# A change to a kernel

A Trainium2 kernel in raw Bass. Each change is traced through the code before it is run; then its result is given, and at the end why.

## The inputs

From the reference program:

~~~python
kernel_name = 'mk_decoder_postln_d2_seqx_r4_229e72'
~~~

The reference program's inputs, by name, type and shape:

~~~text
x: float32 [4, 512, 256]
ctx_1024: float32 [4, 1601, 256]
fside_1xSxS2_0: float32 [1, 512, 1601]
mask_BxS2_if1: int32 [4, 1601]
L0_attn_theta_K: float32 [256, 256]
L0_attn_theta_V: float32 [256, 256]
L0_attn_theta_Q: float32 [256, 256]
L0_attn_W0: float32 [256, 256]
L0_attn_b0: float32 [256]
L0_xattn_W1: float32 [256, 256]
L0_xattn_b1: float32 [256]
L0_xattn_W2: float32 [256, 256]
L0_xattn_b2: float32 [256]
L0_ffn_Wr: float32 [256, 8]
L0_ffn_br: float32 [8]
L0_ffn_Wi: float32 [8, 256, 1024]
L0_ffn_bi: float32 [8, 1024]
L0_ffn_Wg: float32 [8, 256, 1024]
L0_ffn_bg: float32 [8, 1024]
L0_ffn_Wo: float32 [8, 1024, 256]
L0_ffn_bo: float32 [8, 256]
L0_ffn_gamma: float32 [8, 256]
L0_ffn_beta: float32 [8, 256]
L1_attn_w_qkv: float32 [768, 256]
L1_attn_w_out: float32 [256, 256]
L1_xattn_Wq: float32 [256, 256]
L1_xattn_bq: float32 [256]
L1_xattn_Wk: float32 [256, 256]
L1_xattn_bk: float32 [256]
L1_xattn_Wv: float32 [256, 256]
L1_xattn_bv: float32 [256]
L1_xattn_Wo: float32 [256, 256]
L1_xattn_bo: float32 [256]
L1_ffn_ln_gamma: float32 [256]
L1_ffn_ln_beta: float32 [256]
L1_ffn_fc1_q: int32 [256, 1024]
L1_ffn_fc1_scales: float32 [2, 1024]
L1_ffn_fc1_bias: float32 [1024]
L1_ffn_fc2_q: int32 [1024, 256]
L1_ffn_fc2_scales: float32 [8, 256]
L1_ffn_fc2_bias: float32 [256]
~~~

## The kernel

This version passes the check below. Parts that the changes do not touch are left out, as marked.

~~~python
import math
from contextlib import ExitStack
import numpy as np
import concourse.bass as bass
from concourse import mybir
P = 128
B, S, D = 4, 512, 256
T = B * S
NT = T // P
KD = D // P
TPB = S // P
S2 = 1601
# ... lines 13 to 26 left out
class Norm:
    def __init__(self, ctx, nc, name, X, eps, side=None):
        self.nc, self.X, self.eps = nc, X, eps
# ... lines 30 to 45 left out
    def statistics(self, dve, c, sum_ready, first=0, per=1):
        for t in range(c * TPB, (c + 1) * TPB):
            dve.wait_ge(sum_ready, first + t // per + 1)
# ... lines 49 to 57 left out
    def inverse_deviation(self, pool, c, tiles=None):
        first, end = tiles or (c * TPB, (c + 1) * TPB)
        g = slice(first, end)
        pool.wait_ge(self.mv_ready, end)
# ... lines 62 to 81 left out
    def finish(self, dve, sum_ready, first=0, out=None):
        for c in range(B + 1):
            if c < B:
                self.statistics(dve, c, sum_ready, first)
# ... lines 86 to 89 left out
        nc.tensor.matmul(bank, ident, x, start=True, stop=True)
# ... lines 91 to 105 left out
def phase_ttt(nc, ctx, dram, X, XT, ident, early):
# ... lines 107 to 126 left out
    loaded, small_loaded, x_loaded = sem("loaded"), sem("small_loaded"), sem("x_loaded")
# ... lines 128 to 163 left out
    with nc.Block() as block:
        @block.sync
        def _(sp):
# ... lines 167 to 176 left out
            sp.dma_start(ident[:], dram["identity"]).then_inc(loaded, 16)
# ... lines 178 to 185 left out
        def _(pe):
# ... lines 187 to 300 left out
            pe.wait_ge(loaded, 16)
# ... lines 302 to 514 left out
class Early:
    def __init__(self, ctx, nc, dram):
        self.nc, self.dram = nc, dram
# ... lines 518 to 526 left out
        self.loaded, self.scaled, self.high, self.low, self.stored = (sem(f"split_{n}") for n in ("loaded", "scaled", "high", "low", "stored"))
    def places(self, W1, W2T, small, W12, free):
        self.W1, self.W2T, self.W12 = W1, W2T, W12
        self.b1, self.b2, self.b12 = (small[:, i * KD:(i + 1) * KD] for i in range(3))
        self.w = free[:, 0, 0:PIECE]
        self.parts = free[:, 1, 0:PIECE].bitcast(F16).rearrange("p (a w) -> p a w", a=2)
    def sync(self, sp):
        dram = self.dram
# ... lines 535 to 541 left out
    def sync_pieces(self, sp, steps_done, steps):
        for n in range(SPLIT_FROM):
# ... lines 544 to 546 left out
            sp.dma_start(self.w, self.dram["w_experts"][e, :, q * PIECE:(q + 1) * PIECE]).then_inc(self.loaded, 16)
# ... lines 548 to 611 left out
    def piece(self, pool, n, step):
        g = self.nc.gpsimd
        if step == 0:
            pool.wait_ge(self.loaded, 16 * (n + 1))
# ... lines 616 to 624 left out
class Route:
    def __init__(self, ctx, nc, dram, XT):
        self.nc, self.dram, self.XT = nc, dram, XT
# ... lines 628 to 632 left out
        self.loaded, self.x_stored = sem("loaded"), sem("x_stored")
        self.routed, self.logits_ready, self.top_ready = sem("routed"), sem("logits_ready"), sem("top_ready")
        self.index_ready, self.index_known = sem("index_ready"), sem("index_known")
    def sync(self, sp):
        sp.dma_start(self.Wr[:], self.dram["L0_ffn_Wr"]).then_inc(self.loaded, 16)
        sp.dma_start(self.br[:], self.dram["L0_ffn_br"]).then_inc(self.loaded, 16)
        sp.dma_start(self.lanes[:], self.dram["moe_lanes"]).then_inc(self.loaded, 16)
    def tensor(self, pe, c, out, tiles=range(TPB)):
        if c == 0:
            pe.wait_ge(self.loaded, 48)
# ... lines 643 to 647 left out
    def vector(self, dve, c, out, nth=None, first=0, end=TPB):
        v, u, nth, tiles = self.nc.vector, c % 2, c if nth is None else nth, range(first, end)
        dve.wait_ge(self.routed, nth + 1)
        v.tensor_tensor(self.logits[:, u, first:end], out[:, first * E:end * E].rearrange("p (t e) -> p t e", e=E),
                        self.br[:].rearrange("p (a e) -> p a e", a=1).broadcast_to([P, end - first, E]), ALU.add).then_inc(self.logits_ready, 1)
# ... lines 653 to 655 left out
        dve.wait_ge(self.top_ready, c * TPB + end)
# ... lines 657 to 660 left out
        dve.wait_ge(self.index_ready, c * TPB + end)
        v.tensor_copy(self.index_f[:, c * TPB + first:c * TPB + end, :], self.index8[:, first:end, 0:2]).then_inc(self.index_known, 1)
class Pieces:
    def __init__(self):
        self.jobs = [("T", 0, 0), ("T", 0, 1), ("N", 0, 0), ("N", 0, 1), ("N", 0, 2)]
        self.first = len(self.jobs)
# ... lines 667 to 687 left out
def phase_cross0(nc, ctx, dram, X, XT, ident, early, route):
# ... lines 689 to 757 left out
    with nc.Block() as block:
# ... lines 759 to 915 left out
        def _(act):
# ... lines 917 to 952 left out
            def turned_last(h, n, first, end):
                r = use[("x", B - 1, h)]
                act.wait_ge(last_turned, 2 * n + h + 1)
                a(XT[:, h, (B - 1) * S + first * P:(B - 1) * S + end * P], ring[r % 3][:, first * P:end * P], ACT.Copy).then_inc(last_copied, 1)
# ... lines 957 to 1103 left out
        self.dram = dram
# ... lines 1105 to 1118 left out
def phase_moe(nc, ctx, held, dram, X, XT, ident, gathered, carried, route):
    sb = lambda n, s, dt=F32: ctx.enter_context(nc.sbuf_tensor(f"C_{n}", s, dt))
    ps = lambda n, s: ctx.enter_context(nc.psum_tensor(f"C_{n}", s, F32))
    sem = lambda n: held.enter_context(nc.semaphore(f"C_{n}"))
    sems = lambda n, k: [sem(f"{n}{i}") for i in range(k)]
    y_rows, scattered, N, target_i = carried.y_rows, carried.scattered, carried.N, carried.target_i
# ... lines 1125 to 1131 left out
    top8, index_f, share = route.top8, route.index_f, carried.share
    chosen, mask = sb("chosen", [P, 2, E, NT]), sb("mask", [P, E, NT], F16)
    upto, before = sb("upto", [P, E * NT]), sb("before", [P, E * NT])
# ... lines 1135 to 1181 left out
    with nc.Block(no_gpsimd_drain=True) as block:
        @block.sync
        def _(sp):
# ... lines 1185 to 1200 left out
            carried.load_weights(sp)
        @block.tensor
        def _(pe):
# ... lines 1204 to 1227 left out
            def first(s, j):
# ... lines 1229 to 1255 left out
            for s in range(TILES + 1):
                at = round_x_after(s)
                if s < TILES:
                    for j in range(at):
                        first(s, j)
                if s >= 1:
                    second(s - 1, 0)
                if s < TILES:
                    first(s, at)
# ... lines 1265 to 1268 left out
                if s < TILES:
                    for j in range(at + 1, NF):
                        first(s, j)
# ... lines 1272 to 1549 left out
class HeadPlaces:
    def __init__(self, ctx, nc, name, n_keys, extra, causal, qd, kd, mask_rows, consts, loaded, early, stored):
        self.loaded, self.early, self.stored = loaded, early, stored
        slots = len(loaded)
# ... lines 1554 to 1575 left out
    def load_pair(self, eng, g, a):
        slot, landed = g % self.slots, self.loaded[g % self.slots]
# ... lines 1578 to 1583 left out
class Heads:
    def __init__(self, ctx, nc, name, n_keys, places, V, ATT, idents, tri, ahead, behind, order, start=None):
        self.nc, self.n_keys, self.causal, self.start = nc, n_keys, places.causal, start
        self.places, self.KS, self.QS, self.slots, self.R = places, places.KS, places.QS, places.slots, places.R
        self.V, self.ATT, self.tri, self.ahead, self.behind = V, ATT, tri, ahead, behind
        self.ident, self.ident_half, self.ident_score = idents
# ... lines 1590 to 1599 left out
        held = lambda kinds: sum(kind in kinds for kind in self.order)
        assert (held("SB"), held("MB"), held("V"), held("R"), held("T")) == (self.n_ops, self.n_max, self.L, 1, 1)
# ... lines 1602 to 1702 left out
    def maxima_of(self, pe, n, m):
        g, i, p, qt, c = self.max_parts(m)
        slot = g % self.slots
        if i == 0:
            pe.wait_ge(self.places.loaded[slot], self.turn_of(g) * self.places.loads)
# ... lines 1708 to 1735 left out
    def scores_of(self, pe, s):
        g, first, w = self.op_parts(s)
        slot = g % self.slots
        if first == 0:
# ... lines 1740 to 1742 left out
        for i in range(first, first + w):
# ... lines 1744 to 1750 left out
    def bias_scores(self, pe, s):
        g, first, w = self.op_parts(s)
        for i in range(first, first + w):
# ... lines 1754 to 1805 left out
        before = self.tiles_before(g, i + w - 1)
# ... lines 1807 to 1842 left out
    def divide(self, dve, n, g):
# ... lines 1844 to 1848 left out
        v.tensor_tensor(self.ATT[:, :, g * STRIPS * DH:(g + 1) * STRIPS * DH].rearrange("p t (u d) -> p t u d", d=DH), token[:, :, :, 0:DH],
# ... lines 1850 to 1863 left out
class OutProjection:
    def __init__(self, ctx, nc, name, X, XT, ATT, ident, WoT, bias, side=None):
        self.nc, self.X, self.XT, self.ATT, self.ident, self.WoT, self.bias, self.name = nc, X, XT, ATT, ident, WoT, bias, name
# ... lines 1867 to 1869 left out
        self.loaded, self.turned, self.copied = sem("loaded"), sem("turned"), sem("copied")
# ... lines 1871 to 1880 left out
    def sync(self, sp):
        sp.dma_start(self.W[:], self.WoT.rearrange("(k p) d -> p k d", p=P)).then_inc(self.loaded, 16)
        if self.bias is not None:
            bo, bv = self.bias
            sp.dma_start(self.bo[:], bo.partition_broadcast(P)).then_inc(self.loaded, 16)
            sp.dma_start(self.bv[:], bv).then_inc(self.loaded, 16)
    def attended(self, pe, c):
        for h in range(KD):
            self.attended_half(pe, c, h)
    def attended_half(self, pe, c, h):
        if c >= 1:
            pe.wait_ge(self.copied, KD * (c - 1) + h + 1)
        for t in range(TPB):
            last = self.nc.tensor.transpose(self.turn_ps[h][:, t * P:(t + 1) * P], self.ATT[:, t, c * D + h * P:c * D + (h + 1) * P], self.ident[:])
        last.then_inc(self.turned, 1)
    def shift(self, pe):
        pe.wait_ge(self.loaded, self.need)
# ... lines 1898 to 1900 left out
    def project(self, pe, c):
        pe.wait_ge(self.copied, KD * (c + 1))
        if c == 0:
            pe.wait_ge(self.loaded, self.need)
# ... lines 1905 to 1916 left out
    def tensor(self, pe):
        self.attended(pe, 0)
        for c in range(B):
            if c + 1 < B:
                self.attended(pe, c + 1)
# ... lines 1922 to 1959 left out
class FeedForwardWeights:
    def __init__(self, ctx, nc, dram, XT, dst, loaded, stored):
        self.nc, self.dst, self.loaded, self.stored = nc, dst, loaded, stored
# ... lines 1963 to 1967 left out
    def load(self, pool, i):
# ... lines 1969 to 1972 left out
        pool.dma_start(self.q.bitcast(I32).rearrange("p (k f) -> p k f", f=width), q.rearrange("(k p) f -> p k f", p=P)).then_inc(self.loaded, 16)
        pool.dma_start(self.w.rearrange("p (k f) -> p k f", f=width), scales.partition_broadcast(P)).then_inc(self.loaded, 16)
    def split(self, pool, i):
        g = self.nc.gpsimd
        pool.wait_ge(self.loaded, 32 * (i + 1))
# ... lines 1978 to 1998 left out
START_ITEMS = (("shift",), ("attended", 0, 0), ("attended", 0, 1), ("attended", 1, 0), ("project", 0), ("attended", 1, 1), ("project", 1),
               ("attended", 2, 0), ("project", 2), ("attended", 2, 1), ("project", 3), ("project", 4), ("project", 5), ("turn", 0), ("turn", 1))
START_AFTER = 3
class LastStart:
    def __init__(self, ctx, nc, dram, X, XT, ATT, ident, weights):
        sb = lambda n, s, dt=F32: ctx.enter_context(nc.sbuf_tensor(f"F_{n}", s, dt, side="right"))
        sem = lambda n: ctx.enter_context(nc.semaphore(f"F_{n}"))
        self.nc, self.dram, self.X, self.XT, self.ATT, self.ident, self.weights = nc, dram, X, XT, ATT, ident, weights
        self.after = OutProjection(ctx, nc, "Eo", X, XT, ATT, ident, dram["cross_WoT"], (dram["bo"], dram["bv"]), "right")
# ... lines 2008 to 2014 left out
        self.after.turn_ps = [banks[0][:, h, :] for h in range(KD)]
        self.after.out_ps = [banks[1][:, i, :].rearrange("p (q d) -> p q d", d=D) for i in range(2)]
    def normed_tile(self, t):
        c = t // TPB
        return self.ATT[:, t % TPB, c * D:(c + 1) * D]
# ... lines 2020 to 2035 left out
    def tensor(self, pe, item):
# ... lines 2037 to 2039 left out
        if kind == "attended":
# ... lines 2041 to 2046 left out
        if kind == "turn":
            pe.wait_ge(self.after.copied, KD * (B - 1))
            self.turn_half(pe, 0, at[0])
    def banks_free(self, pe):
        pe.wait_ge(self.after.sum_ready, (B - 1) * TPB // 2)
        pe.wait_ge(self.copied, KD)
    def again(self, dve, c):
        self.after.norm.normalize(dve, c)
        self.norm_in.statistics(dve, c, self.after.norm.normed)
    def normed_again(self, dve, c):
        dve.wait_ge(self.norm_in.rstd_ready, c + 1)
        dve.wait_ge(self.after.turned, KD * (c + 1))
        for t in range(c * TPB, (c + 1) * TPB):
            self.nc.vector.tensor_scalar(self.normed_tile(t), self.X[:, t, :], self.norm_in.mv[:, t, 0:1], self.norm_in.rstd[:, t:t + 1],
                                         ALU.subtract, ALU.mult).then_inc(self.norm_in.normed, 1)
    def vector(self, dve, item):
        v, after = self.nc.vector, self.after
        kind, *at = item
        if kind == "shift":
            after.shifted(dve)
            dve.wait_ge(self.weights.low, 2)
            dve.wait_ge(self.scale_loaded, 32)
        if kind == "attended":
            c, h = at
            dve.wait_ge(after.turned, KD * c + h + 1)
            v.tensor_copy(self.XT[:, h, c * S:(c + 1) * S], after.turn_ps[h]).then_inc(after.copied, 1)
        if kind == "project":
            j = at[0]
            after.add_pair(dve, j)
            if j == 1:
                after.norm.statistics(dve, 0, after.sum_ready, per=2)
            if j == 2:
                self.again(dve, 0)
            if j == 3:
                after.norm.statistics(dve, 1, after.sum_ready, per=2)
            if j == 4:
                self.normed_again(dve, 0)
            if j == 5:
                self.again(dve, 1)
                after.norm.statistics(dve, 2, after.sum_ready, per=2)
        if kind == "turn":
            h = at[0]
            dve.wait_ge(self.turned, h + 1)
            v.tensor_scalar(self.HT[:, 0, h, :], after.turn_ps[h], self.gamma[:, h:h + 1], self.beta[:, h:h + 1], ALU.mult, ALU.add).then_inc(self.copied, 1)
            if h == KD - 1:
                dve.wait_ge(self.copied, KD)
                v.tensor_copy(self.HT_parts[:, 0, 0], self.HT[:, 0]).then_inc(self.ht_high, 1)
    def low(self, pool, c):
        pool.wait_ge(self.ht_high, c + 1)
        self.nc.gpsimd.tensor_tensor(self.HT_parts[:, c, 1], self.HT[:, c % 2], self.HT_parts[:, c, 0], ALU.subtract).then_inc(self.ht_low, 1)
    def pool(self, pool):
        after, norm_in = self.after, self.norm_in
        after.norm.setup(pool)
        norm_in.setup(pool)
        for c in range(B - 1):
            after.base(pool, c)
        after.norm.inverse_deviation(pool, 0)
        norm_in.inverse_deviation(pool, 0)
        after.norm.inverse_deviation(pool, 1)
        after.base(pool, B - 1)
        norm_in.inverse_deviation(pool, 1)
# ... lines 2108 to 2114 stand in the diff
            if heads.start is not None:
                heads.places.all_stored(sp)
                heads.start.sync(sp)
            heads.sync(sp)
        @block.gpsimd
        def _(pool):
            heads.places.all_stored(pool)
            for g in range(GROUPS):
                if g >= heads.places.early:
                    heads.load(pool, g)
                if beside is not None:
# ... lines 2126 to 2131 stand in the diff
        @block.scalar
        def _(act):
            heads.places.all_stored(act)
            heads.scalar(act)
        @block.vector
# ... lines 2137 to 2143 stand in the diff
    w, tri, share = carried.w, carried.tri, carried.share
    stored = [ctx.enter_context(nc.semaphore(f"D_stored{n}")) for n in range(SPLIT_SLOTS)]
    places = HeadPlaces(ctx, nc, "Dh", S, CAUSAL, True, qd, kd, None, (dram["self_k_rows"], dram["self_q_rows"]), loaded, 4,
                        [(stored[n], 32 * B) for n in range(SPLIT_SLOTS)])
    with ExitStack() as own:
        sb = lambda n, s, dt=F32: own.enter_context(nc.sbuf_tensor(f"D_{n}", s, dt))
        sem = lambda n: own.enter_context(nc.semaphore(f"D_{n}"))
        sems = lambda n, k: [sem(f"{n}{i}") for i in range(k)]
        Y = sb("Y", [P, B, 2, TPB, D])
        w_high, w_low = (sb(n, [P, KD, 3 * D], F16) for n in ("w_high", "w_low"))
        x_high, x_low = (sb(n, [P, KD, T], F16) for n in ("x_high", "x_low"))
        parts = sb("parts", [P, SPLIT_SLOTS, PARTS, S], F16)
        banks = [own.enter_context(nc.psum_tensor(f"D_bank{i}", [P, S], F32)) for i in range(SPLIT_SLOTS)]
        v_ps = [own.enter_context(nc.psum_tensor(f"D_v{i}", [P, D], F32)) for i in range(2)]
        turn_ps = [own.enter_context(nc.psum_tensor(f"D_turn{i}", [P, S], F32)) for i in range(KD)]
        norm = Norm(own, nc, "D_norm", X, LN_EPS)
        ones_ready, cast_ready = sem("ones_ready"), sem("cast_ready")
        w_high_ready, w_low_ready, x_low_ready = sem("w_high_ready"), sem("w_low_ready"), sem("x_low_ready")
        y_loaded, mixed, sum_ready, turned, copied = sems("y_loaded", B), sem("mixed"), sem("sum_ready"), sem("turned"), sem("copied")
        product, high_ready, low_ready = (sems(n, SPLIT_SLOTS) for n in ("product", "high_ready", "low_ready"))
        first_loaded = sems("first_loaded", TPB)
        v_product, v_copied = sem("v_product"), sem("v_copied")
        items = [(which, hf) for hf in range(KD) for which in range(2)]
        factor = (0.25 * SCALE / W_SCALE, SCALE / W_SCALE)
        terms = [(k, a, x) for k in range(KD) for a, x in ((w_high, x_high), (w_high, x_low), (w_low, x_high))]
        with nc.Block(no_gpsimd_drain=True) as block:
            @block.sync
            def _(sp):
                carried.all_scattered(sp)
                for t in range(TPB):
                    for k in range(2):
                        sp.dma_start(Y[:, 0, k, t, :], carried.y_rows[(k * NT + t) * P:(k * NT + t + 1) * P]).then_inc(first_loaded[t], 16)
                for b in range(1, B):
                    for k in range(2):
                        rows = carried.y_rows[(k * NT + b * TPB) * P:(k * NT + (b + 1) * TPB) * P]
                        sp.dma_start(Y[:, b, k], rows.rearrange("(t p) d -> p t d", p=P)).then_inc(y_loaded[b], 16)
                places.load_consts(sp)
                for b in range(B):
                    for n, (which, hf) in enumerate(items):
                        u = slice(b * H + hf * (H // KD), b * H + (hf + 1) * (H // KD))
                        dst, both, again = ((qd, slice(1, 3), 0), (kd, slice(0, 2), 2))[which]
                        sp.wait_ge(low_ready[n], b + 1)
                        sp.dma_start(dst[both, u].rearrange("g u d s -> (u d) g s"), parts[:, n]).then_inc(stored[n], 16)
                        sp.dma_start(dst[again, u].rearrange("u d s -> (u d) s"), parts[:, n, 0, :]).then_inc(stored[n], 16)
            @block.tensor
            def _(pe):
                mm = nc.tensor.matmul
                def value(t):
                    if t >= 2:
                        pe.wait_ge(v_copied, t - 1)
                    for i, (k, a, x) in enumerate(terms):
                        last = mm(v_ps[t % 2][:], x[:, k, t * P:(t + 1) * P], a[:, k, 2 * D:3 * D], start=(i == 0), stop=(i == len(terms) - 1))
                    last.then_inc(v_product, 1)
                def half(b, n):
                    which, hf = items[n]
                    if b >= 1:
                        pe.wait_ge(low_ready[n], b)
                    for i, (k, a, x) in enumerate(terms):
                        last = mm(banks[n][:], a[:, k, which * D + hf * P:which * D + (hf + 1) * P], x[:, k, b * S:(b + 1) * S],
                                  start=(i == 0), stop=(i == len(terms) - 1))
                    last.then_inc(product[n], 1)
# ... lines 2205 to 2208 left out
                pe.wait_ge(carried.w_loaded, 32)
# ... lines 2210 to 2220 left out
            def _(act):
# ... lines 2222 to 2232 left out
                act.wait_ge(carried.w_loaded, 32)
# ... lines 2234 to 2241 left out
                            copy_turned(nc, act, x_high, turn_ps, b + 1, turned, copied)
            @block.gpsimd
            def _(pool):
                norm.setup(pool)
                nc.gpsimd.memset(V[:], 1.0).then_inc(ones_ready, 1)
                for b in range(B - 1):
                    norm.inverse_deviation(pool, b)
                for n in range(SPLIT_SLOTS):
                    pool.wait_ge(stored[n], 32)
                for g in range(places.slots):
                    for a in range(2):
                        places.load_pair(pool, g, a)
                    if g == 0:
                        norm.inverse_deviation(pool, B - 1)
            @block.vector
            def _(dve):
                v = nc.vector
                def mix(b, k):
                    if b:
                        dve.wait_ge(y_loaded[b], 32)
                    for t in range(b * TPB, (b + 1) * TPB):
                        if b == 0 and k == 0:
                            dve.wait_ge(first_loaded[t], 32)
                        if k == 1:
                            dve.wait_ge(mixed, t + 1)
                        v.scalar_tensor_tensor(X[:, t, :], Y[:, b, k, t % TPB, :], share[:, k, t:t + 1], X[:, t, :],
                                               ALU.mult, ALU.add).then_inc((mixed, sum_ready)[k], 1)
                def low(b, n):
                    dve.wait_ge(high_ready[n], b + 1)
                    v.scalar_tensor_tensor(parts[:, n, 1, :], banks[n][:], factor[items[n][0]], parts[:, n, 0, :],
                                           ALU.mult, ALU.subtract).then_inc(low_ready[n], 1)
                def rest_x(b):
                    for h in range(KD):
                        at = slice(b * S, (b + 1) * S)
                        dve.wait_ge(copied, KD * b + h + 1)
                        v.tensor_tensor(x_low[:, h, at], turn_ps[h][:], x_high[:, h, at], ALU.subtract).then_inc(x_low_ready, 1)
                v.tensor_copy(ident_half[:], ident[:]).then_inc(cast_ready, 1)
                v.tensor_scalar(ident_score[:], ident[:], SCORE, None, ALU.mult).then_inc(cast_ready, 1)
                dve.wait_ge(w_high_ready, 1)
                v.scalar_tensor_tensor(w_low[:], w[:], W_SCALE, w_high[:], ALU.mult, ALU.subtract).then_inc(w_low_ready, 1)
                mix(0, 0)
                mix(0, 1)
                norm.statistics(dve, 0, sum_ready)
                norm.normalize(dve, 0)
                mix(1, 0)
                rest_x(0)
                mix(1, 1)
                norm.statistics(dve, 1, sum_ready)
                for b in range(B):
                    low(b, 0)
                    if b + 1 < B:
                        norm.normalize(dve, b + 1)
                    low(b, 1)
                    if b + 2 < B:
                        mix(b + 2, 0)
                    low(b, 2)
                    if b + 2 < B:
                        mix(b + 2, 1)
                    if b + 1 < B:
                        rest_x(b + 1)
                    if b + 2 < B:
# ... lines 2303 to 2308 stand in the diff
def phase_cross1(nc, ctx, last, dram, X, XT, ident, ATT, weight_parts, loaded, weights_moved):
    qd = nc.dram_tensor("E_qd", (2 * 3, UNITS, DH // 2, S), F16, kind="Internal").ap()
    kd = nc.dram_tensor("E_kd", (2 * 3, UNITS, DH // 2, S2), F16, kind="Internal").ap()
    mask_rows = nc.dram_tensor("E_mask_rows", (B, 1, 2, S2), F16, kind="Internal").ap()
    V = ctx.enter_context(nc.sbuf_tensor("E_V", [P, NK2, UNITS * VW], F32))
    ident_half = ctx.enter_context(nc.sbuf_tensor("E_ident_half", [P, P], F16))
    KC = S2 // KEY_CHUNK
    starts, widths = zip(*[chunk_at(c) for c in range(KC)])
    CW = widths[-1]
    KEYS = B * KC
    RING = KC
    items = [(b, c) for b in range(B) for c in range(KC)]
    for b, place in enumerate(QUERY_PLACES):
        items.insert(place, (b, None))
    ITEMS = len(items)
    key_at = [p for p, (_, c) in enumerate(items) if c is not None]
    row_stored, *stored = ([ctx.enter_context(nc.semaphore(f"E_{n}{i}")) for i in range(2)] for n in ("row_stored", "stored0_", "stored1_"))
    places = HeadPlaces(ctx, nc, "Eh", S2, 1, False, qd, kd, mask_rows, (dram["cross_k_rows"], dram["cross_q_rows"]), loaded, 1,
                        [(row_stored[i], 16 * (KEYS // 2)) for i in range(2)] + [(stored[i][m], 16 * (ITEMS // 2)) for i in range(2) for m in range(2)])
    tiles = [list(range(3 * c, 3 * c + 3)) for c in range(KC)]
    tiles[-1] = list(range(3 * (KC - 1), NK2))
    value_ops = [(b, c, kts) for b in range(B) for c in range(KC)
                 for kts in [tiles[c][0:2]] + [[kt] for kt in tiles[c][2:]]]
    ops_of = [[i for i, (b, c, _) in enumerate(value_ops) if b * KC + c == n] for n in range(KEYS)]
    with ExitStack() as own:
        sb = lambda n, s, dt=F32: own.enter_context(nc.sbuf_tensor(f"E_{n}", s, dt))
        sem = lambda n: own.enter_context(nc.semaphore(f"E_{n}"))
        sems = lambda n, k: [sem(f"{n}{i}") for i in range(k)]
        wq, w_parts = sb("wq", [P, KD, D]), sb("w_parts", [P, 2, 2, KD, D], F16)
        bq, bk = (sb(n, [P, 2]) for n in ("bq", "bk"))
        rotary = sb("rotary", [P, 4, S2])
        mask = sb("mask", [P, S2], I32)
        keep = sb("keep", [P, 2, CW], BF16)
        halves = sb("halves", [P, 2 * KD * S2], F16)
        mask_row = sb("mask_row", [1, 2, CW], F16)
        t, other = sb("t", [P, 2, 2, S]), sb("other", [P, 2, S])
        parts = sb("parts", [P, 2, PARTS, 2, S], F16)
        staged = t[:].rearrange("p a m s -> p (a m) s")
        pair_ps = [own.enter_context(nc.psum_tensor(f"E_pair{i}", [P, 2, S], F32)) for i in range(2)]
        after = OutProjection(own, nc, "Do", X, XT, ATT, ident, dram["self_WoT"], None)
        after.make_banks(own)
        v_ps = after.out_ps
        wk_loaded, wv_loaded, wq_loaded, turn_loaded = sem("wk_loaded"), sem("wv_loaded"), sem("wq_loaded"), sems("turn_loaded", KC)
        w_scaled, w_high, w_low, bias_scaled = (sem(n) for n in ("w_scaled", "w_high", "w_low", "bias_scaled"))
        ctx_loaded, mask_loaded = sems("ctx_loaded", RING), sems("mask_loaded", RING)
        bias_loaded = sem("bias_loaded")
        product, rotated, summed, kept, high_ready, low_ready = (sem(n) for n in ("product", "rotated", "summed", "kept", "high_ready", "low_ready"))
        keep_ready, row_ready = sem("keep_ready"), sem("row_ready")
        v_product, v_copied, chunk_read = sem("v_product"), sem("v_copied"), sem("chunk_read")
        ones_ready, cast_ready = sem("ones_ready"), sem("cast_ready")
        def part_of(p):
            b, c = items[p]
            if c is None:
                return b, None, 0, S
            return b, b * KC + c, starts[c], widths[c]
        def chunk(n, a, k, first, end):
            _, _, c0, w = part_of(key_at[n])
            return halves[:, 2 * KD * c0:2 * KD * (c0 + w)].rearrange("p (a k w) -> p a k w", a=2, w=w)[:, a, k, first:end]
        def first_sync(sp):
            def load_context(n):
                b, _, c0, w = part_of(key_at[n])
                if n >= RING:
# ... lines 2371 to 2392 left out
            def store(p):
# ... lines 2394 to 2398 left out
                dst, first, last = (qd, slice(2, 6), slice(0, 2)) if n is None else (kd, slice(0, 4), slice(4, 6))
                u = slice(b * H, (b + 1) * H)
                sp.dma_start(dst[first, u, :, c0:c0 + w].rearrange("g u d s -> (u d) g s"),
# ... lines 2402 to 2516 left out
                pool.wait_ge(high_ready, n + 1)
                tt(parts[:, n % 2, 1, :, 0:w], t[:, n % 2, :, 0:w], parts[:, n % 2, 0, :, 0:w], ALU.subtract).then_inc(low_ready, 1)
            def first_loads(a):
                for i in range(2):
                    pool.wait_ge(row_stored[i], 16 * (KC // 2))
                    for m in range(2):
                        pool.wait_ge(stored[i][m], 16 * len(range(i, QUERY_PLACES[0] + 1, 2)))
                places.load_pair(pool, 0, a)
            for n in range(ITEMS):
                pool.wait_ge(kept, n + 1)
                lower(n)
                if n - QUERY_PLACES[0] - 2 in (0, 1):
                    first_loads(n - QUERY_PLACES[0] - 2)
        def first_vector(dve):
            v = nc.vector
            v.tensor_copy(ident_half[:], ident[:]).then_inc(cast_ready, 1)
            after.vector(dve)
            def keep_of(n):
                _, _, c0, w = part_of(key_at[n])
                dve.wait_ge(mask_loaded[n % RING], 16 * (n // RING + 1))
                if n >= 2:
                    dve.wait_ge(kept, key_at[n - 2] + 1)
                    dve.wait_ge(row_ready, n - 1)
                v.tensor_scalar(keep[:, n % 2, 0:w], mask[:, c0:c0 + w], 0.0, SCALE, ALU.not_equal, ALU.mult).then_inc(keep_ready, 1)
            for n in range(ITEMS):
                b, kn, c0, w = part_of(n)
                bias = bq if kn is None else bk
                if kn is not None:
                    keep_of(kn)
                    if kn < KC:
                        dve.wait_ge(turn_loaded[kn], 16)
                    if kn == 0:
                        dve.wait_ge(bias_loaded, 16)
                        v.tensor_scalar(bk[:], bk[:], E_SCALE, None, ALU.mult).then_inc(bias_scaled, 1)
                        dve.wait_ge(bias_scaled, 1)
                elif b == 0:
                    dve.wait_ge(wq_loaded, 32)
                    v.tensor_scalar(bq[:], bq[:], E_SCALE * E_QUERY, None, ALU.mult).then_inc(bias_scaled, 1)
                    dve.wait_ge(bias_scaled, 2)
                dve.wait_ge(product, n + 1)
                if n >= 2:
                    dve.wait_ge(low_ready, n - 1)
                if n >= 1:
                    dve.wait_ge(summed, n)
                for m in range(2):
                    v.scalar_tensor_tensor(t[:, n % 2, m, 0:w], pair_ps[n % 2][:, m, 0:w], bias[:, m:m + 1],
                                           rotary[:, 2 * m, c0:c0 + w], ALU.add, ALU.mult)
                    last = v.scalar_tensor_tensor(other[:, m, 0:w], pair_ps[n % 2][:, 1 - m, 0:w], bias[:, 1 - m:2 - m],
                                                  rotary[:, 2 * m + 1, c0:c0 + w], ALU.add, ALU.mult)
                last.then_inc(rotated, 1)
                dve.wait_ge(rotated, n + 1)
                v.tensor_tensor(t[:, n % 2, :, 0:w], t[:, n % 2, :, 0:w], other[:, :, 0:w], ALU.add).then_inc(summed, 1)
                dve.wait_ge(summed, n + 1)
                if kn is None:
                    dve.sem_inc(kept, 1)
                else:
                    v.tensor_tensor(t[:, n % 2, :, 0:w], t[:, n % 2, :, 0:w], keep[:, kn % 2:kn % 2 + 1, 0:w].broadcast_to([P, 2, w]),
                                    ALU.mult).then_inc(kept, 1)
    with ExitStack() as own:
        beside = FeedForwardWeights(last, nc, dram, XT, weight_parts, *weights_moved)
        start = LastStart(last, nc, dram, X, XT, ATT, ident, beside)
        heads = Heads(own, nc, "Eh", S2, places, V, ATT, (ident, ident_half, None), None, 6, 2,
# ... lines 2579 to 2584 stand in the diff
                first_sync(sp)
                sp.wait_ge(low_ready, ITEMS)
                sp.wait_ge(v_copied, len(value_ops))
                places.all_stored(sp)
                start.sync(sp)
                heads.sync(sp)
            @block.gpsimd
            def _(pool):
                first_gpsimd(pool)
                places.all_stored(pool)
                for g in range(GROUPS):
# ... lines 2596 to 2601 stand in the diff
                first_tensor(pe)
                pe.wait_ge(rotated, ITEMS)
                pe.wait_ge(v_copied, len(value_ops))
                heads.tensor(pe)
            @block.scalar
            def _(act):
                first_scalar(act)
                act.wait_ge(low_ready, ITEMS)
                places.all_stored(act)
                heads.scalar(act)
                start.warm_up(act)
            @block.vector
            def _(dve):
                first_vector(dve)
                dve.wait_ge(v_copied, len(value_ops))
                heads.vector(dve)
    return start
RING = 8
STORES = [(c * TPB, (c + 1) * TPB) for c in range(B - 1)] + [(NT - TPB, NT - 1), (NT - 1, NT)]
def phase_last(nc, ctx, dram, X, XT, ident, ATT, weight_parts, out, start):
    sb = lambda n, s, dt=F32: ctx.enter_context(nc.sbuf_tensor(f"F_{n}", s, dt))
    ps = lambda n, s: ctx.enter_context(nc.psum_tensor(f"F_{n}", s, F32))
    sem = lambda n: ctx.enter_context(nc.semaphore(f"F_{n}"))
    w2_parts = sb("w2_parts", [P, 2, NF, D], F16)
    sig = sb("sig", [P, 2, S])
    hidden, hidden_parts = sb("hidden", [P, 4, S]), sb("hidden_parts", [P, 2, RING, S], F16)
    b1, b2, small_loaded = start.b1, start.b2, start.small_loaded
    after, norm_in, gamma, beta, HT, HT_parts = start.after, start.norm_in, start.gamma, start.beta, start.HT, start.HT_parts
    w1_parts = start.weights.parts
    turn_ps = after.turn_ps = [ps(f"turn{h}", [P, S])[:] for h in range(KD)]
    after.out_ps = [bank.rearrange("p (q d) -> p q d", d=D) for bank in turn_ps]
    y1_ps = [ps(f"y1_{i}", [P, S]) for i in range(2)]
    y2_ps = [ps(f"y2_{t}", [P, S]) for t in range(TPB)]
    norm_out = Norm(ctx, nc, "F_out", X, LN_EPS)
    w_loaded, narrowed = sem("w_loaded"), sem("narrowed")
    turned, copied, ht_high, ht_low = start.turned, start.copied, start.ht_high, start.ht_low
    y1_ready, sig_ready, hidden_ready, hidden_high, hidden_low = (sem(n) for n in ("y1_ready", "sig_ready", "hidden_ready", "hidden_high", "hidden_low"))
    y2_ready, sum_ready, base_ready, half_b2, stored = sem("y2_ready"), sem("sum_ready"), sem("base_ready"), sem("half_b2"), sem("stored")
    with nc.Block() as block:
        @block.sync
        def _(sp):
            sp.dma_start(w2_parts[:].rearrange("p a k d -> p a (k d)"), weight_parts).then_inc(w_loaded, 16)
            for first, end in STORES:
                sp.wait_ge(norm_out.normed, end)
                sp.dma_start(out[first * P:end * P, :].rearrange("(t p) d -> p t d", p=P), X[:, first:end, :]).then_inc(stored, 16)
            sp.wait_ge(stored, 16 * len(STORES))
        @block.tensor
        def _(pe):
            mm = nc.tensor.matmul
            def turn(c):
                for h in range(KD):
                    start.turn_half(pe, c, h)
            def widen(c, j):
                n = c * NF + j
                if j == 0:
                    pe.wait_ge(ht_low, c + 1)
                if n >= 2:
                    pe.wait_ge(hidden_ready, n - 1)
                for k in range(KD):
                    f = slice(k * F + j * P, k * F + (j + 1) * P)
                    for i, (a, x) in enumerate(((0, 0), (0, 1), (1, 0))):
                        last = mm(y1_ps[n % 2][:], w1_parts[:, a, f], HT_parts[:, c, x, k, :],
# ... lines 2664 to 2678 left out
            after.attended(pe, B - 1)
# ... lines 2680 to 2761 left out
        def _(dve):
# ... lines 2763 to 2781 left out
            def normalize(first, end):
                for n in range(first, end):
# ... lines 2784 to 2858 left out
        "ctx": a["ctx_1024"], "ctxT": a["ctx_1024"].transpose(0, 2, 1), "fside": a["fside_1xSxS2_0"][0],
        "L0_ffn_Wr": a["L0_ffn_Wr"].reshape(KD, P, E).transpose(1, 0, 2), "L0_ffn_br": np.tile(a["L0_ffn_br"], (P, 1)),
        "moe_lanes": np.tile(np.arange(E), (P, 1)).astype(np.float32), "moe_table": moe_table, "moe_lists": moe_lists, "moe_prefix": moe_prefix,
        "moe_bias": np.concatenate([a[n].reshape(E, NF, P).transpose(2, 0, 1) for n in ("L0_ffn_bi", "L0_ffn_bg")], axis=2),
        "w_experts": np.concatenate([a[n].reshape(E, k, P, -1).transpose(0, 2, 1, 3).reshape(E, P, -1)
                                     for n, k in (("L0_ffn_Wi", KD), ("L0_ffn_Wg", KD), ("L0_ffn_Wo", NF))], axis=2),
        "expert_tail": np.tile(np.stack([a["L0_ffn_bo"], a["L0_ffn_gamma"], a["L0_ffn_beta"]], axis=1), (P, 1, 1, 1)),
        "wqkvT": a["L1_attn_w_qkv"].T, "self_WoT": a["L1_attn_w_out"].T,
        "causal_tri": causal_tri, "self_q_rows": self_q_rows, "self_k_rows": self_k_rows,
        "cross_q_rows": cross_q_rows, "cross_k_rows": cross_k_rows,
        "wqT": a["L1_xattn_Wq"].T[:, pairs], "wkT": a["L1_xattn_Wk"].T[:, pairs], "wvT": a["L1_xattn_Wv"].T,
        "bq": columns(a["L1_xattn_bq"][pairs]), "bk": columns(a["L1_xattn_bk"][pairs]),
        "bv": columns(a["L1_xattn_bv"]), "bo": a["L1_xattn_bo"], "cross_WoT": a["L1_xattn_Wo"].T, "rotary": rotary,
        "mask": np.repeat(a["mask_BxS2_if1"][:, None, :], P, axis=1),
        "thKT": a["L0_attn_theta_K"].T, "thQT": a["L0_attn_theta_Q"].T, "thVT": a["L0_attn_theta_V"].T,
        "L0_attn_theta_K": a["L0_attn_theta_K"], "L0_attn_theta_Q": a["L0_attn_theta_Q"],
        "W0T": a["L0_attn_W0"].T, "L0_attn_b0": a["L0_attn_b0"],
        "identity": np.eye(P, dtype=np.float32),
        "x": x,
        "xT": x.T,
        "L1_ffn_ln_gamma": columns(a["L1_ffn_ln_gamma"]),
        "L1_ffn_ln_beta": columns(a["L1_ffn_ln_beta"]),
        "L1_ffn_fc1_q": a["L1_ffn_fc1_q"],
        "L1_ffn_fc1_scales": a["L1_ffn_fc1_scales"],
        "L1_ffn_fc1_bias": columns(a["L1_ffn_fc1_bias"]),
        "L1_ffn_fc2_q": a["L1_ffn_fc2_q"],
        "L1_ffn_fc2_scales": a["L1_ffn_fc2_scales"],
        "L1_ffn_fc2_bias": a["L1_ffn_fc2_bias"],
    }
    return laid
def renew_semaphores(nc):
    released = nc.released_uncleared_semaphores
    nc.all_engine_barrier(sems_to_clear=range(min(released), max(released) + 1))
def build_program(nc, dram, out):
    with ExitStack() as ctx:
        X = ctx.enter_context(nc.sbuf_tensor("X", [P, NT, D], F32))
        XT = ctx.enter_context(nc.sbuf_tensor("XT", [P, KD, T], F32))
        ident = ctx.enter_context(nc.sbuf_tensor("ident", [P, P], F32))
        dram["w_split"] = nc.dram_tensor("w_split", (E, P, 2, WCOL), F16, kind="Internal").ap()
        weight_parts = nc.dram_tensor("W2_parts", (P, 2, KD * F), F16, kind="Internal").ap()
        dram["ctx_parts"] = nc.dram_tensor("ctx_parts", (B, P, 2 * KD * S2), F16, kind="Internal").ap()
        dram["x_rows"] = nc.dram_tensor("x_rows", (T, D), F32, kind="Internal").ap()
        gathered = [ctx.enter_context(nc.semaphore(f"C_gathered{i}")) for i in range(X_SLOTS)]
        self_loaded, cross_loaded = ([ctx.enter_context(nc.semaphore(f"{name}_loaded{i}")) for i in range(slots)] for name, slots in (("Dh", 4), ("Eh", 3)))
        weights_moved = [ctx.enter_context(nc.semaphore(f"W_{n}")) for n in ("loaded", "stored")]
        carried = Carried(ctx, nc, dram)
        routed = ExitStack()
        route = Route(routed, nc, dram, XT)
        with ExitStack() as both:
            early = Early(both, nc, dram)
            with ExitStack() as own:
                phase_ttt(nc, own, dram, X, XT, ident, early)
            renew_semaphores(nc)
            with ExitStack() as own:
                phase_cross0(nc, own, dram, X, XT, ident, early, route)
        renew_semaphores(nc)
        with ExitStack() as outer:
            with ExitStack() as both:
                carried.place(both, nc)
                held = both.enter_context(ExitStack())
                with ExitStack() as own:
# ... lines 2920 to 2928 stand in the diff
            with ExitStack() as own:
                phase_last(nc, own, dram, X, XT, ident, attended, weight_parts, out, start)
def kernel(**inputs):
    import concourse.bacc as bacc
    from concourse.bass_utils import run_bass_kernel_spmd
    a = {k: np.asarray(v) for k, v in inputs.items()}
    columns = lambda v: np.ascontiguousarray(v.reshape(-1, P).T)
    laid = lay_out(a, columns)
    nc = bacc.Bacc("TRN2", target_bir_lowering=False, num_devices=1)
    arrays, dram = {}, {}
    for name, v in laid.items():
        v = np.ascontiguousarray(v)
        arrays[f"in_{name}_dram"] = v
        dram[name] = nc.dram_tensor(f"in_{name}_dram", v.shape, mybir.dt.from_np(v.dtype), kind="ExternalInput").ap()
    out = nc.dram_tensor("out_0_dram", (T, D), F32, kind="ExternalOutput").ap()
    build_program(nc, dram, out)
    r = run_bass_kernel_spmd(nc, [arrays], core_ids=[0])
    return r.results[0]["out_0_dram"].reshape(B, S, D)
~~~

## The check

Each version is built for the chip and then run in the instruction-level simulator with its race detector on. The run must end, and the outputs must be finite and agree with the reference within bounds. A version can fail by a data race, a semaphore race, a deadlock, NaN or inf, wrong values, a read of memory that it has not written, or a refusal by the build. The simulator fills memory that was never written with NaN and refuses most reads of bytes that still belong to an earlier tile.

## Change 1, to the kernel above

~~~diff
--- before.py
+++ after.py
@@ -2108,7 +2108,15 @@
         after.norm.inverse_deviation(pool, 2)
         self.low(pool, 0)
         pool.wait_ge(self.weights.stored, 16)
+def runs_of(ids):
+    ids = sorted(ids)
+    cuts = [i for i in range(len(ids)) if i == 0 or ids[i] != ids[i - 1] + 1] + [len(ids)]
+    return [(ids[a], ids[b - 1] + 1) for a, b in zip(cuts, cuts[1:])]
+def spent_semaphores(nc):
+    free = set(nc.free_semaphores)
+    return runs_of([s for s in nc.released_uncleared_semaphores if s in free])
 def run_heads(nc, heads, beside=None):
+    spent = spent_semaphores(nc)
     with nc.Block(no_gpsimd_drain=True) as block:
         @block.sync
         def _(sp):
@@ -2126,6 +2134,8 @@
                     beside.beside(pool, g)
             if heads.start is not None:
                 heads.start.pool(pool)
+            for first, end in spent:
+                pool.sem_clear(range(first, end))
         @block.tensor
         def _(pe):
             heads.tensor(pe)
@@ -2137,7 +2147,7 @@
         def _(dve):
             heads.vector(dve)
 CAUSAL = TPB - 1
-def phase_self(nc, ctx, dram, X, XT, ident, ATT, carried, loaded):
+def phase_self(nc, ctx, held, dram, X, XT, ident, ATT, carried, loaded):
     qd, kd = (nc.dram_tensor(f"D_{n}", (3, UNITS, DH, S), F16, kind="Internal").ap() for n in ("qd", "kd"))
     V = ctx.enter_context(nc.sbuf_tensor("D_V", [P, TPB, UNITS * VW], F32))
     ident_half, ident_score = (ctx.enter_context(nc.sbuf_tensor(f"D_{n}", [P, P], F16)) for n in ("ident_half", "ident_score"))
@@ -2303,6 +2313,7 @@
                         norm.statistics(dve, b + 2, sum_ready)
                     low(b, 3)
     with ExitStack() as own:
+        held.close()
         run_heads(nc, Heads(own, nc, "Dh", S, places, V, ATT, (ident, ident_half, ident_score), tri, 6, 4,
                             "S V B S T B B V B S R V B B V S S M M"))
 QUERY_PLACES = (6, 9, 12, 15)
@@ -2579,6 +2590,7 @@
                       "M S M S M S S M V S M S M V M S S M V S M M S S M S V M S M S V M S S M V M S S M "
                       "V M S S M V M S S M M S M S M S V M S M S V M S S M V S M S M S V R S M S M V S T", start)
         start.use_banks(heads.max_ps)
+        spent = spent_semaphores(nc)
         with nc.Block(no_gpsimd_drain=True) as block:
             @block.sync
             def _(sp):
@@ -2596,6 +2608,8 @@
                     if g >= places.early:
                         heads.load(pool, g)
                     beside.beside(pool, g)
+                for first, end in spent:
+                    pool.sem_clear(range(first, end))
                 start.pool(pool)
             @block.tensor
             def _(pe):
@@ -2920,9 +2934,8 @@
                     phase_moe(nc, own, held, dram, X, XT, ident, gathered, carried, route)
                 attended = outer.enter_context(nc.sbuf_tensor("attended", [P, TPB, UNITS * DH], F32))
                 with ExitStack() as own:
-                    phase_self(nc, own, dram, X, XT, ident, attended, carried, self_loaded)
+                    phase_self(nc, own, held, dram, X, XT, ident, attended, carried, self_loaded)
             routed.close()
-            renew_semaphores(nc)
             last = outer.enter_context(ExitStack())
             with ExitStack() as own:
                 start = phase_cross1(nc, own, last, dram, X, XT, ident, attended, weight_parts, cross_loaded, weights_moved)
~~~

### Trace

1. Inventory of the hunks.
 - Hunk 1 adds `runs_of` and `spent_semaphores`, and takes `spent` in `run_heads` before the Block.
 - Hunk 2 has Pool clear those runs at the end of its queue in `run_heads`.
 - Hunk 3 passes `held` into `phase_self`.
 - Hunk 4 calls `held.close()` before `Heads` of "Dh" is built.
 - Hunk 5 takes `spent` in `phase_cross1` after `Heads` and `LastStart` are built.
 - Hunk 6 has Pool clear them after the group loop, before `start.pool(pool)`.
 - Hunk 7 removes `renew_semaphores(nc)` (an all-engine barrier with clears) before `phase_cross1`.
 - No tile, bank, shape or DMA changes.

2. `runs_of` by hand. For ids {40,41,42,50,52,53}, the cuts are [0,3,4,6]. The runs are (40,43), (50,51), (52,54), half open, and `range(first, end)` covers exactly the ids. For an empty set the cuts are [0], `zip` gives nothing, and no clear is emitted. The old call cleared min to max, live ids in the middle included; the new one leaves gaps alone. No id that still has an owner is cleared, because `if s in free` drops any id that has an owner.

3. Is a live semaphore affected by no longer being cleared inside the old range? `self_loaded` is used only by "Dh" places. `cross_loaded` and `weights_moved` are first used in `phase_cross1`, so they stand at 0. `gathered` has no printed use after the moe phase. The `carried` semaphores serve moe and `phase_self`. A nonzero remainder in those meets no later wait in the printed lines.

4. Clears in `run_heads` for "Dh". `spent` holds the `D_` semaphores of the first `own` (such as `y_loaded`, `product`, `low_ready`, `v_copied`) and, through `held.close()`, the `C_` ones. The first D block ended before this Block begins, so every use by another engine lies on the far side of the block boundary.
 - Could a DMA increment still be in flight? `first_loaded[t]` and `y_loaded[b]` are waited at 32, their full counts, so these have landed.
 - `stored` lives in `ctx`, is still waited by `all_stored`, and is not free.
 - `no_gpsimd_drain=True` leaves Pool undrained. Its increments on own semaphores are the norm's, whose last round `normalize(dve, 3)` needs, and `ones_ready`, whose waiter is in a left-out part. Nothing open is visible here.

5. `held.close()` before `Heads(...)`: could "Dh" take a dirty `C_` id? Already in the passing kernel, the D `own` semaphores are released and uncleared when "Dh" `Heads` allocates, and its counting waits work. So the builder hands out other ids while enough remain. Closing `held` adds more released ids and takes no clean one away. The `C_` semaphores are created through `held` only, and no tile is on that stack in the printed lines. The later exit of `both` finds `held` empty.

6. Removed barrier before `phase_cross1`. The waits that go with it are those of the barrier. The "Dh" Block still ends ahead of the cross Block, and V, Q and K memory reused by E was released before too. Pool's clears are the last entries of its queue in "Dh", ahead of its part in the block end. E semaphores that take cleared ids are therefore first used after the clear. The ids of "Dh" `Heads` and of `routed` come free only later and stay dirty. Are there enough others? The printed E names come to roughly 50, plus `Heads` and `F_` names. The D and `C_` ids cleared in "Dh" are about as many again, beside what was never used. The Trainium skill gives 256 semaphores per core, of which some are reserved. The exact total cannot be formed, as many names are left out.

7. Clears in `phase_cross1`. Here the first `own` stack has already closed in Python, yet `first_sync`, `first_tensor` and the others emit inside this very Block. So `spent` also contains `E_low_ready`, `E_v_copied`, `E_rotated`, `E_product` and more, live in the same Block. Is every wait on them ahead of Pool's clear?
 - PE passes `pe.wait_ge(v_copied, len(value_ops))` before `heads.tensor(pe)`. Pool's late loads reuse 3 slots, so they need PE to have finished earlier groups. That should put PE's old waits first.
 - ACT passes `low_ready` before `heads.scalar`, and DVE passes `v_copied` before `heads.vector`. PE's value products for earlier groups need ACT, and its ring of banks needs the readers. These come first through PE.
 - Unwaited last increments such as `chunk_read` are on PE before its later head signals.

8. SP is the hard one. It runs `sp.wait_ge(low_ready, ITEMS)`, `sp.wait_ge(v_copied, ...)` and `all_stored(sp)`, then `start.sync` and `heads.sync`. Pool's `all_stored` proves only that SP issued its stores, and those come before these two waits. An order from SP's waits to the clear needs PE, and so Pool, to depend on something `heads.sync` issues. `load_pair(self, eng, g, a)` takes the engine and half as arguments, and PE waits on `loaded[slot]` at `turn * loads`. If SP loads part of each slot, PE's groups follow SP's waits, and Pool's last loads follow PE. The bodies of `heads.sync` and `heads.load` are left out, so this chain is neither shown nor refuted. If no such chain exists, this is a clear unordered with a wait.

9. After the clear, does anything use the E semaphores? `start.pool` uses `after`, `norm_in`, `weights` and `ht_high`, which are allocated on `last` and so not free. `phase_last` comes after the Block, and its new ids are then clean. DMA counts on E loads (`wk_loaded`, `ctx_loaded`, `turn_loaded`) are consumed by first-part work before heads start. No later waiter is visible.

10. Weighing. The "Dh" clears and the removed barrier close on the block boundary. The riskiest new access is Pool's `sem_clear` over the E semaphores beside SP's waits on `low_ready` and `v_copied`. The line that would close it is `pe.wait_ge(self.places.loaded[slot], self.turn_of(g) * self.places.loads)`, if SP feeds the slots. No printed line shows a certain fault, so the forecast is a pass, with a semaphore race as the chief alternative.

Verdict before the run: it passes the check (chance of passing: 62 in 100).

### Result

The version passed the check.

## Why change 1 passed

A near version failed with a semaphore race:

~~~text
SemaphoreRace: Pool (I-12871) clears semaphore 193:Dh_av_copied from 11 to 0 but is not ordered after these increments of it, which may then land after it:
  Activation (I-15131) (incremented it to 11)
~~~

From that version to this one:

~~~diff
--- before.py
+++ after.py
@@ -2113,6 +2113,9 @@
     cuts = [i for i in range(len(ids)) if i == 0 or ids[i] != ids[i - 1] + 1] + [len(ids)]
     return [(ids[a], ids[b - 1] + 1) for a, b in zip(cuts, cuts[1:])]
+def spent_semaphores(nc):
+    free = set(nc.free_semaphores)
+    return runs_of([s for s in nc.released_uncleared_semaphores if s in free])
 def run_heads(nc, heads, beside=None):
-    spent = runs_of(nc.released_uncleared_semaphores)
+    spent = spent_semaphores(nc)
     with nc.Block(no_gpsimd_drain=True) as block:
         @block.sync
@@ -2145,5 +2148,5 @@
             heads.vector(dve)
 CAUSAL = TPB - 1
-def phase_self(nc, ctx, dram, X, XT, ident, ATT, carried, loaded):
+def phase_self(nc, ctx, held, dram, X, XT, ident, ATT, carried, loaded):
     qd, kd = (nc.dram_tensor(f"D_{n}", (3, UNITS, DH, S), F16, kind="Internal").ap() for n in ("qd", "kd"))
     V = ctx.enter_context(nc.sbuf_tensor("D_V", [P, TPB, UNITS * VW], F32))
@@ -2311,4 +2314,5 @@
                     low(b, 3)
     with ExitStack() as own:
+        held.close()
         run_heads(nc, Heads(own, nc, "Dh", S, places, V, ATT, (ident, ident_half, ident_score), tri, 6, 4,
                             "S V B S T B B V B S R V B B V S S M M"))
@@ -2587,4 +2591,5 @@
                       "V M S S M V M S S M M S M S M S V M S M S V M S S M V S M S M S V R S M S M V S T", start)
         start.use_banks(heads.max_ps)
+        spent = spent_semaphores(nc)
         with nc.Block(no_gpsimd_drain=True) as block:
             @block.sync
@@ -2604,4 +2609,6 @@
                         heads.load(pool, g)
                     beside.beside(pool, g)
+                for first, end in spent:
+                    pool.sem_clear(range(first, end))
                 start.pool(pool)
             @block.tensor
@@ -2928,5 +2935,5 @@
                 attended = outer.enter_context(nc.sbuf_tensor("attended", [P, TPB, UNITS * DH], F32))
                 with ExitStack() as own:
-                    phase_self(nc, own, dram, X, XT, ident, attended, carried, self_loaded)
+                    phase_self(nc, own, held, dram, X, XT, ident, attended, carried, self_loaded)
             routed.close()
             last = outer.enter_context(ExitStack())
~~~

The change could most easily have broken in the choice of ids that Pool clears in `run_heads`. `spent` is taken after `Heads(...)` has been built as the argument, so the new owners already hold their ids. The line that keeps it right is `return runs_of([s for s in nc.released_uncleared_semaphores if s in free])`, with `free = set(nc.free_semaphores)`.

The near version used `runs_of(nc.released_uncleared_semaphores)` alone. Its message names `193:Dh_av_copied`, a semaphore of the running heads, cleared from 11 to 0 by Pool while Activation's increment to 11 is not ordered before the clear. `runs_of` fills no gaps, so 193 itself stood in the released list although it had an owner. How it stayed or came there is the builder's affair and is not printed.

The filter drops every owned id. What remains in that Block are ids without an owner, whose earlier uses lie in earlier Blocks (the moe phase for the `C_` ids, the first D Block for the `D_` ids). The deciding rule comes from the message: a clear must be ordered after every earlier increment of the semaphore. In the passing kernel no such clear ran beside the heads; `renew_semaphores(nc)` cleared at an all-engine barrier between phases.

On a chip. No chip run of this version is shown, and a pass in the simulator leaves that open.

The trace in hindsight. The forecast was right. Step 2 decided it: "`if s in free` drops any id that has an owner".

- Step 5 is false in "The `C_` semaphores are created through `held` only": `build_program` creates `C_gathered{i}` through `ctx`. The conclusion stands, since those stay owned and are filtered.
- Step 5's "hands out other ids while enough remain" was a guess. The near message shows an owned id in the released list, so being listed did not keep an id out of use; that makes the filter essential.
- Step 9 is false in placing all that `start.pool` uses on `last`: `weights.stored` is one of `weights_moved`, which `build_program` creates through `ctx`. The conclusion stands, since it is owned and so not free.

Steps 7 and 8 rested on left-out bodies (`heads.sync`, `heads.load`) for the order of the `phase_cross1` clears. The pass settles for the checker that those clears were ordered, but not by which line. It also settles that ids sufficed in step 6.

To carry over. When clears of released semaphores move from a barrier into a running Block, check that the cleared set excludes ids already given to new owners, and that each clear is ordered after every earlier increment and wait on the ids it keeps.
